# A change to a kernel

A Trainium2 kernel in Tile for eight cores. Each change is traced through the code before it is run; then its result is given, and at the end why.

## The inputs

From the reference program:

~~~python
kernel_name = 'mk_macaron_d1_jaxref_r8_f296b4'
~~~

The reference program's inputs, by name, type and shape, before any split over the cores:

~~~text
L0_attn_x: bfloat16 [4, 512, 128]
L0_attn_wq: bfloat16 [128, 16, 64]
L0_attn_bq: bfloat16 [16, 64]
L0_attn_wk: bfloat16 [128, 16, 64]
L0_attn_bk: bfloat16 [16, 64]
L0_attn_wv: bfloat16 [128, 16, 64]
L0_attn_bv: bfloat16 [16, 64]
L0_attn_wo: bfloat16 [16, 64, 128]
L0_attn_bo: bfloat16 [128]
L0_ffn_gate_w: bfloat16 [128, 8]
L0_ffn_gate_b: bfloat16 [8]
L0_ffn_w1: bfloat16 [8, 128, 512]
L0_ffn_b1: bfloat16 [8, 512]
L0_ffn_w2: bfloat16 [8, 512, 128]
L0_ffn_b2: bfloat16 [8, 128]
L0_ffn_ln_g: bfloat16 [128]
L0_ffn_ln_b: bfloat16 [128]
~~~

## The kernel

This version passes the check below.

~~~python
import concourse.bass as bass
from concourse import mybir
from concourse.libnrt import get_dma_mask_from_physical, logical_to_physical_core_id
AF = mybir.ActivationFunctionType
OP = mybir.AluOpType
BF = mybir.dt.bfloat16
F32 = mybir.dt.float32
ET = mybir.EngineType
EPS_LN = 1e-5
EPS_Z = 1e-6
TEMP = 0.9
NE = 8
def input_shard_spec():
    return {"L0_attn_x": ("core_a", ("core_b", "hbm"), None), "L0_attn_wo": (("core_b", "hbm"), None, None)}
def _route(arm, rank):
    lg = arm.logical
    node = arm.node_id_4
    me = logical_to_physical_core_id(lg, node, trn_type="TRN2")
    dst = logical_to_physical_core_id(lg - lg % 8 + rank, node, trn_type="TRN2")
    mask = get_dma_mask_from_physical(me, dst)
    return dict(pid=dst % 8, routing_id=arm.pa.rid, dma_engine_mask=mask), bin(mask).count("1")
def kernel(tc, ins, outs):
    nc = tc.nc
    V, S, G, T = nc.vector, nc.scalar, nc.gpsimd, nc.tensor
    out = outs[0]
    ins = {k: v[tuple(slice(None) for _ in v.shape)] for k, v in ins.items()}
    nosync = mybir.DependencyInfo(mybir.DependencyClass.NoSync, mybir.DependencyReason.DATA)
    def behind(i, after):
        tc.add_manual_dep(i.ins, after.ins.name, nosync, reason="issue order")
    with (
        tc.sbuf_pool(name="const", bufs=1) as cp,
        tc.sbuf_pool(name="work", bufs=4) as wp,
        tc.sbuf_pool(name="small", bufs=6) as sp,
        tc.psum_pool(name="big", bufs=4) as pbig,
        tc.psum_pool(name="py", bufs=2) as py,
        tc.psum_pool(name="pf", bufs=1) as pf,
        tc.psum_pool(name="pm", bufs=1) as pm,
    ):
        def row_bc(ap, n, p=128):
            return ap.rearrange("(o d) -> o d", o=1).to_broadcast([p, n])
        def ctile(shape, dt, name):
            return cp.tile(shape, dt, name=name)
        x0 = ctile([128, 2, 128], BF, "x0")
        w1s = ctile([128, NE, 512], BF, "w1s")
        w1 = ctile([128, NE, 512], BF, "w1")
        w2 = ctile([128, NE, 4, 128], BF, "w2")
        gwb = ctile([128, 8], BF, "gwb")
        g0b = ctile([128, 8], BF, "g0b")
        b2sb = ctile([8, 128], BF, "b2sb")
        lng_b = ctile([128, 128], BF, "lng_b")
        lnb_b = ctile([128, 128], BF, "lnb_b")
        bo_b = ctile([128, 128], BF, "bo_b")
        bq_r = ctile([64, 128], BF, "bq_r")
        mone = ctile([128, 1], F32, "mone")
        bkv = ctile([128, 512], BF, "bkv")
        wk = ctile([128, 1024], BF, "wk")
        wv = ctile([128, 1024], BF, "wv")
        wq = ctile([128, 1024], BF, "wq")
        wo = ctile([128, 2, 128], BF, "wo")
        wtile = ctile([128, 512], BF, "wtile")
        idf = ctile([128, 128], F32, "idf")
        idb = ctile([128, 128], BF, "idb")
        mt = ctile([128, 128], BF, "mt")
        mhalf = ctile([128, 1], F32, "mhalf")
        xn = ctile([128, 4, 128], F32, "xn")
        ones = ctile([128, 128], BF, "ones")
        dum = ctile([128, 1], F32, "dum")
        gw = ctile([128, 8], F32, "gw")
        gp = ctile([128, 128], F32, "gp")
        lnb_h = ctile([128, 128], F32, "lnb_h")
        ind = ctile([64, 4, 128], BF, "ind")
        selz = ctile([16, 8, 2, 64], BF, "selz")
        ksb = ctile([128, 2, 8, 16], BF, "ksb")
        kvp = ctile([128, 2, 4, 136], BF, "kvp")
        kvr = ctile([128, 2, 4, 136], BF, "kvr")
        kv2 = ctile([128, 2, 2, 128], F32, "kv2")
        kvs = ctile([128, 2, 128], BF, "kvs")
        w2s = ctile([128, 2, 2, 128], BF, "w2s")
        gath = ctile([128, 2, 8, 128], BF, "gath")
        x1 = ctile([128, 2, 128], F32, "x1")
        x2 = ctile([128, 2, 128], F32, "x2")
        x1b = ctile([128, 2, 128], F32, "x1b")
        xo = ctile([128, 2, 128], BF, "xo")
        xaT = ctile([128, 2, 128], BF, "xaT")
        km = ctile([128, 2, 1024], BF, "km")
        vv = ctile([128, 2, 1024], BF, "vv")
        qm = ctile([128, 2, 8, 128], BF, "qm")
        qz = ctile([128, 2, 8, 128], BF, "qz")
        W2 = ctile([128, 2, 8, 128], BF, "W2")
        G.memset(bkv[:], 1.0)
        G.memset(bq_r[:], 1.0)
        P = nc.sync
        def ld_w1(e):
            P.dma_start(out=w1s[:, e:e + 2], in_=ins["L0_ffn_w1"][e:e + 2].rearrange("e d f -> d e f"))
        def ld_w2(e):
            P.dma_start(out=w2[:, e:e + 2], in_=ins["L0_ffn_w2"][e:e + 2].rearrange("e (p j) d -> p e j d", j=4))
        P.dma_start(out=x0[:], in_=ins["L0_attn_x"].rearrange("b p d -> p b d"))
        ld_w1(0)
        P.dma_start(out=w1[127:128], in_=ins["L0_ffn_b1"].rearrange("(o e) f -> o e f", o=1))
        ld_w1(2)
        ld_w2(0)
        ld_w1(4)
        ld_w2(2)
        ld_w1(6)
        ld_w2(4)
        P.dma_start(out=b2sb[:], in_=ins["L0_ffn_b2"])
        ld_w2(6)
        P.dma_start(out=lng_b[:], in_=row_bc(ins["L0_ffn_ln_g"], 128))
        P.dma_start(out=lnb_b[:], in_=row_bc(ins["L0_ffn_ln_b"], 128))
        P.dma_start(out=wk[:], in_=ins["L0_attn_wk"].rearrange("f h d -> f (h d)"))
        P.dma_start(out=bkv[0:33:32], in_=ins["L0_attn_bk"].rearrange("(a h) d -> a (h d)", a=2))
        P.dma_start(out=bkv[64:97:32], in_=ins["L0_attn_bv"].rearrange("(a h) d -> a (h d)", a=2))
        P.dma_start(out=wv[:], in_=ins["L0_attn_wv"].rearrange("f h d -> f (h d)"))
        P.dma_start(out=bo_b[:], in_=row_bc(ins["L0_attn_bo"], 128))
        P.dma_start(out=wq[:], in_=ins["L0_attn_wq"].rearrange("f h d -> f (h d)"))
        bq_f = ins["L0_attn_bq"].rearrange("(c t) d -> c (t d)", t=2)
        P.dma_start(out=bq_r[0:4, :], in_=bq_f[0:4])
        P.dma_start(out=bq_r[32:36, :], in_=bq_f[4:8])
        P.dma_start(out=wo[:], in_=ins["L0_attn_wo"].rearrange("(c t) m f -> (t m) c f", t=2))
        class Blk:
            pass
        last_pow = [None]
        def rstd(mv):
            ve = sp.tile([128, 1], F32, name="ve")
            V.tensor_scalar(ve[:], mv[:, 1:2], EPS_LN, None, op0=OP.add)
            r = sp.tile([128, 1], F32, name="rstd")
            last_pow[0] = G.tensor_tensor(r[:], ve[:], mhalf[:], op=OP.pow)
            return r
        def stats(xap):
            st = sp.tile([128, 6], F32, name="st")
            V.bn_stats(st[:], xap)
            mv = sp.tile([128, 2], F32, name="mv")
            V.bn_aggr(mv[:], st[:])
            return mv, rstd(mv)
        def prep(e, act):
            ps = pbig.tile([128, 512], F32, name="big")
            T.matmul(ps[:], mt[:], w1s[:, e, :], start=True, stop=True)
            if act:
                S.copy(w1[0:127, e], ps[0:127])
            else:
                V.tensor_copy(w1[0:127, e], ps[0:127])
        def normed(k, i, xb, mv, r):
            V.tensor_scalar(xn[:, i, 0:127], xb[:, 0:127], mv[:, 0:1], r[:], op0=OP.subtract, op1=OP.mult)
            k.tp = pm.tile([128, 128], F32, name="m")
            T.transpose(k.tp[:], xn[:, i], idf[:])
            k.xT = wp.tile([128, 128], BF, name="xT")
            V.tensor_copy(k.xT[:], k.tp[:])
            k.xTf = wp.tile([128, 128], F32, name="xTf")
            S.copy(k.xTf[:], k.tp[:])
        def gates(k):
            lg = pm.tile([128, 8], F32, name="m")
            T.matmul(lg[:], k.xTf[:], gw[:], start=True, stop=True)
            yield
            u = sp.tile([128, 8], F32, name="u")
            V.tensor_copy(u[:], lg[:])
            yield
            mx = sp.tile([128, 8], F32, name="mx")
            V.max(mx[:], u[:])
            yield
            a = sp.tile([128, 8], F32, name="a")
            V.scalar_tensor_tensor(a[:], u[:], mx[:, 0:1], u[:], op0=OP.subtract, op1=OP.add)
            yield
            w = sp.tile([128, 8], F32, name="w")
            V.tensor_scalar(w[:], a[:], mx[:, 1:2], None, op0=OP.subtract)
            th = sp.tile([128, 8], F32, name="th")
            S.activation(th[:], w[:], AF.Tanh, scale=0.5 / TEMP)
            yield
            kh = sp.tile([128, 8], F32, name="kh")
            V.tensor_scalar(kh[:], u[:], mx[:, 1:2], 0.5, op0=OP.is_ge, op1=OP.mult)
            yield
            k.p = sp.tile([128, 8], F32, name="p")
            V.scalar_tensor_tensor(k.p[:], th[:], 1.0, kh[:], op0=OP.add, op1=OP.mult)
            k.acc = wp.tile([128, 128], F32, name="acc")
            yield
        def up(k, e):
            k.h = getattr(k, "h", {})
            hps = pbig.tile([128, 4, 128], F32, name="big")
            for j in range(4):
                T.matmul(hps[:, j], w1[:, e, :].rearrange("d (p j) -> d j p", j=4)[:, j, :], k.xT[:], start=True, stop=True, skip_group_check=True)
            k.h[e] = wp.tile([128, 4, 128], BF, name="hT")
            return S.activation(k.h[e][:], hps[:], AF.Gelu)
        def down(k, e, first):
            y = py.tile([128, 128], F32, name="y")
            for j in range(4):
                T.matmul(y[:], k.h[e][:, j], w2[:, e, j], start=(j == 0), stop=(j == 3))
            if first:
                V.tensor_scalar(k.acc[:], y[:], k.p[:, e:e + 1], None, op0=OP.mult)
            else:
                V.scalar_tensor_tensor(k.acc[:], y[:], k.p[:, e:e + 1], k.acc[:], op0=OP.mult, op1=OP.add)
        def pT(k):
            ptp = pm.tile([8, 128], F32, name="m")
            T.transpose(ptp[:], k.p[:], idf[:])
            k.pT = sp.tile([8, 128], BF, name="pT")
            V.tensor_copy(k.pT[:], ptp[:])
        def bias2(k):
            yb = py.tile([128, 128], F32, name="y")
            T.matmul(yb[:], k.pT[:], b2sb[:], start=True, stop=True)
            V.tensor_tensor(k.acc[:], yb[:], k.acc[:], op=OP.add)
        def finish(k, xres, dst):
            xb2 = wp.tile([128, 128], F32, name="xb2")
            G.tensor_tensor(xb2[:], xres, lnb_h[:], op=OP.add)
            mv, r = stats(k.acc[:])
            t = wp.tile([128, 128], F32, name="t")
            V.scalar_tensor_tensor(t[:], k.acc[:], mv[:, 0:1], gp[:], op0=OP.subtract, op1=OP.mult)
            yield
            V.scalar_tensor_tensor(dst, t[:], r[:], xb2[:], op0=OP.mult, op1=OP.add)
        def ln2(b):
            mv, r = stats(x1[:, b])
            G.tensor_tensor(x1b[:, b], x1[:, b], bo_b[:], op=OP.add)
            yield
            xnb = wp.tile([128, 128], BF, name="xnb")
            V.tensor_scalar(xnb[:], x1[:, b], mv[:, 0:1], r[:], op0=OP.subtract, op1=OP.mult)
            yield
            tp = pm.tile([128, 128], BF, name="m")
            T.transpose(tp[:], xnb[:], idb[:])
            V.tensor_copy(xaT[:, b], tp[:])
            yield
        def chain1(k, b):
            yield from finish(k, x0[:, b], x1[:, b])
            yield from ln2(b)
        def exps(ps):
            e = wp.tile([128, 512], BF, name="e")
            S.activation(e[:], ps, AF.Exp, bias=mone[:])
            return e
        def phi(dst, ps, e):
            V.scalar_tensor_tensor(dst, e[:], 1.0, ps, op0=OP.min, op1=OP.max)
        def kvmm(b, gs):
            pss = []
            for g in gs:
                ps = pbig.tile([128, 512], F32, name="big")
                pss.append(ps)
                n = 2 if g < 2 else 1
                T.matmul(ps[:], ones[32 * g:32 * g + n, :], bkv[32 * g:32 * g + n, :], start=True, stop=False, tile_position=(32 * g, 0), skip_group_check=True)
            for i, g in enumerate(gs):
                h = slice((g % 2) * 512, (g % 2) * 512 + 512)
                T.matmul(pss[i][:], xaT[:, b], (wk, wv)[g // 2][:, h], start=False, stop=True, skip_group_check=True)
            return pss
        def qmm(b):
            pss = []
            for h in range(2):
                ps = pbig.tile([128, 4, 128], F32, name="big")
                pss.append(ps)
                T.matmul(ps[:], bq_r[32 * h:32 * h + 5, :], ind[32 * h:32 * h + 5], start=True, stop=False, tile_position=(32 * h, 0), skip_group_check=True)
            for h in range(2):
                for c in range(4 * h, 4 * h + 4):
                    T.matmul(pss[h][:, c % 4], wq[:, c * 128:(c + 1) * 128], xaT[:, b], start=False, stop=True, skip_group_check=True)
            return [ps[:].rearrange("p c t -> p (c t)") for ps in pss]
        def qdst(b, h):
            return qm[:, b, 4 * h:4 * h + 4].rearrange("p c t -> p (c t)")
        def half(h):
            return slice(512 * h, 512 * h + 512)
        def kvacc(b):
            kvps = [py.tile([128, 4, 128], F32, name="y") for h in range(2)]
            for c in range(8):
                s = slice(c * 128, (c + 1) * 128)
                T.matmul(kvps[c // 4][:, c % 4], vv[:, b, s], km[:, b, s], start=True, stop=True, skip_group_check=True)
            ksp = pm.tile([128, 8], F32, name="m")
            for c in range(8):
                T.matmul(ksp[:, c:c + 1], km[:, b, c * 128:(c + 1) * 128], ones[:, 0:1], start=True, stop=True, skip_group_check=True)
            for h in range(2):
                V.tensor_copy(kvp[0:64, b, 2 * h:2 * h + 2, 0:128].rearrange("p q (c d) -> p q c d", c=2), kvps[h][0:64, :, 0:64].rearrange("p (q c) d -> p q c d", q=2))
                S.copy(kvp[64:128, b, 2 * h:2 * h + 2, 0:128].rearrange("p q (c d) -> p q c d", c=2), kvps[h][64:128, :, 64:128].rearrange("p (q c) d -> p q c d", q=2))
            V.tensor_copy(kvp[:, b, :, 128:136], ksp[:].unsqueeze(1).to_broadcast([128, 4, 8]))
        def kvsend(cc, b):
            for arm in tc.SwitchCoreId([ET.Pool], n=256):
                rank = arm.logical % 8
                tot = 0
                for d in (1, 2, 3, 0):
                    q = (rank + d) % 4
                    rt, n = _route(arm, rank // 4 * 4 + q)
                    tot += n
                    cc.remote_dma(kvr[:, b, rank % 4], kvp[:, b, q], remote_sem=cc.sems[b], **rt)
                cc.wait_inc(cc.sems[b], tot, acquire=[kvr[:, b]])
        def ksums(b):
            for t in range(2):
                r = slice(64 * t, 64 * t + 64)
                with nc.allow_low_precision("bf16 matmul operand"):
                    V.tensor_reduce(ksb[r, b].rearrange("p c h -> p (c h)")[:, t:127 + t:18], kvr[r, b, :, 128:136].rearrange("p s c -> p c s"), axis=mybir.AxisListType.X, op=OP.add)
        def kvsum(b):
            V.tensor_tensor(kv2[:, b], kvr[:, b, 0:2, 0:128], kvr[:, b, 2:4, 0:128], op=OP.add)
            V.tensor_tensor(kvs[:, b], kv2[:, b, 0], kv2[:, b, 1], op=OP.add)
        def w2mm(b):
            w2p = pm.tile([128, 2, 128], F32, name="m")
            for c in range(2):
                for t in range(2):
                    r = slice(64 * t, 64 * t + 64)
                    T.matmul(w2p[r, c], kvs[r, b, 64 * c:64 * c + 64], wo[r, c], start=True, stop=True, tile_position=(64 * t, 64 * t), skip_group_check=True)
            S.copy(w2s[:, b], w2p[:])
        def w2send(cc, b):
            for arm in tc.SwitchCoreId([ET.Pool], n=256):
                rank = arm.logical % 8
                tot = 0
                for d in (1, 2, 3, 0):
                    rt, n = _route(arm, rank // 4 * 4 + (rank + d) % 4)
                    tot += n
                    cc.remote_dma(W2[:, b, 2 * (rank % 4):2 * (rank % 4) + 2], w2s[:, b], remote_sem=cc.sems[4 + b], **rt)
                cc.wait_inc(cc.sems[4 + b], tot, acquire=[W2[:, b]])
        def zfac(b):
            den = pm.tile([128, 16], F32, name="m")
            for c in range(8):
                T.matmul(den[:], qm[:, b, c], ksb[:, b, c], start=(c == 0), stop=(c == 7))
            yield
            de = sp.tile([128, 16], F32, name="de")
            V.tensor_scalar(de[:], den[:], EPS_Z, None, op0=OP.add)
            z = sp.tile([128, 16], F32, name="z")
            V.reciprocal(z[:], de[:])
            zp = pm.tile([16, 128], F32, name="m")
            T.transpose(zp[:], z[:], idf[:])
            yield
            zT = sp.tile([16, 128], BF, name="zT")
            V.tensor_copy(zT[:], zp[:])
            zrs = []
            for h in range(2):
                zr = pbig.tile([128, 4, 128], F32, name="big")
                for c in range(4 * h, 4 * h + 4):
                    T.matmul(zr[:, c % 4], selz[:, c].rearrange("p t d -> p (t d)"), zT[:], start=True, stop=True, skip_group_check=True)
                zrs.append(zr)
            yield
            for h in range(2):
                V.tensor_tensor(qz[:, b, 4 * h:4 * h + 4], qm[:, b, 4 * h:4 * h + 4], zrs[h][:], op=OP.mult)
                yield
        def attn_out(b):
            at = py.tile([128, 128], F32, name="y")
            for c in range(8):
                T.matmul(at[:], qz[:, b, c], W2[:, b, c], start=(c == 0), stop=(c == 7))
            V.tensor_tensor(x2[:, b], at[:], x1b[:, b], op=OP.add)
        def run(g):
            for _ in g:
                pass
        def fill(n):
            ps = pf.tile([128, 512], F32, name="f")
            for _ in range(n):
                T.matmul(ps[:], wtile[:, 0:128], wtile[:], start=True, stop=True, skip_group_check=True)
        def step(g, n=1):
            for _ in range(n):
                next(g, None)
        with tc.manual_schedule(engines={ET.DVE, ET.Activation, ET.PE}):
            V.memset(idf[:], 0.0)
            i0 = G.affine_select(out=idf[:], in_=idf[:], pattern=[[-1, 128]], compare_op=OP.not_equal, fill=1.0, base=0, channel_multiplier=1)
            V.memset(wtile[:], 0.0)
            V.memset(dum[:], 0.0)
            S.activation(dum[:], dum[:], AF.Gelu)
            V.memset(mhalf[:], -0.5)
            V.memset(xn[:, :, 127:128], 1.0)
            V.memset(ones[:], 1.0)
            V.memset(g0b[:], 0.0)
            V.memset(mone[:], -1.0)
            V.tensor_copy(idb[:], idf[:])
            i1 = G.affine_select(out=mt[:], in_=idb[:], pattern=[[0, 128]], compare_op=OP.not_equal, fill=-1.0, base=-127, channel_multiplier=1)
            behind(G.dma_start(out=gwb[0:127], in_=ins["L0_ffn_gate_w"][0:127, :]), i0)
            behind(G.dma_start(out=g0b[0:127], in_=ins["L0_ffn_gate_w"][127:128, :].to_broadcast([127, 8])), i0)
            behind(G.dma_start(out=gwb[127:128], in_=ins["L0_ffn_gate_b"].rearrange("(o e) -> o e", o=1)), i0)
            V.memset(gath[:], 0.0)
            with tc.collective(replica_groups=[list(range(8))], shared_outs=[kvr[:], W2[:], gath[:]], sems=6) as cc:
                fill(9)
                kA, kB = Blk(), Blk()
                mA, rA = stats(x0[:, 0])
                mB, rB = stats(x0[:, 1])
                behind(G.memset(selz[:], 1.0), last_pow[0])
                G.affine_select(out=selz[:], in_=selz[:], pattern=[[-2, 8], [-1, 2], [0, 64]], compare_op=OP.is_equal, fill=0.0, base=0, channel_multiplier=1)
                behind(G.memset(ksb[:], 0.0), last_pow[0])
                behind(G.memset(ind[:], 1.0), last_pow[0])
                for g in (0, 32):
                    G.affine_select(out=ind[g:g + 4], in_=ind[g:g + 4], pattern=[[-1, 4], [0, 128]], compare_op=OP.is_equal, fill=0.0, base=0, channel_multiplier=1)
                prep(0, True)
                prep(1, True)
                normed(kA, 0, x0[:, 0], mA, rA)
                normed(kB, 1, x0[:, 1], mB, rB)
                V.tensor_tensor(gw[:], gwb[:], g0b[:], op=OP.subtract)
                gA, gB = gates(kA), gates(kB)
                chA, chB = chain1(kA, 0), chain1(kB, 1)
                seq = [(kA, 0), (kA, 1), (kB, 0), (kA, 2), (kB, 1), (kA, 3), (kB, 2)] + [(kA, e) for e in range(4, 8)] + [(kB, e) for e in range(3, 8)]
                preps = {0: (2, False), 1: (3, True), 3: (4, False), 5: (5, True), 6: (6, False), 7: (7, False)}
                def ffn(seq, hooks):
                    done = set()
                    LA = 2
                    for i in range(len(seq) + LA):
                        if i < len(seq):
                            up(*seq[i])
                        for f in hooks.get(i, ()):
                            f()
                        if i >= LA:
                            k, e = seq[i - LA]
                            down(k, e, id(k) not in done)
                            done.add(id(k))
                def consts():
                    V.tensor_scalar(gp[:], lng_b[:], 0.5, None, op0=OP.mult)
                    V.tensor_scalar(lnb_h[:], lnb_b[:], 0.5, None, op0=OP.mult)
                hooks = {}
                def hook(i, *fs):
                    hooks.setdefault(i, []).extend(fs)
                hook(0, lambda: prep(2, False), lambda: step(gA), lambda: step(gB))
                hook(1, lambda: prep(3, True), lambda: [step(g) for _ in range(6) for g in (gA, gB)])
                hook(2, lambda: prep(4, False))
                hook(4, lambda: prep(5, True))
                hook(5, lambda: prep(6, False))
                hook(6, lambda: prep(7, False))
                hook(9, lambda: pT(kA), lambda: pT(kB))
                hook(8, lambda: consts())
                hook(10, lambda: bias2(kA))
                hook(13, lambda: step(chA), lambda: bias2(kB))
                hook(14, lambda: step(chA))
                hook(15, lambda: step(chA))
                ffn(seq, hooks)
                step(chA)
                ka = kvmm(0, (0, 1))
                va = kvmm(0, (2, 3))
                eka = [exps(ka[h][:]) for h in range(2)]
                for h in range(2):
                    S.copy(vv[:, 0, half(h)], va[h][:])
                step(chB)
                phi(km[:, 0, half(0)], ka[0][:], eka[0])
                step(chB)
                phi(km[:, 0, half(1)], ka[1][:], eka[1])
                fill(3)
                kvacc(0)
                kvsend(cc, 0)
                step(chB)
                qa = qmm(0)
                eqa = [exps(qa[h]) for h in range(2)]
                step(chB)
                kb = kvmm(1, (0, 1))
                ekb = [exps(kb[h][:]) for h in range(2)]
                phi(qdst(0, 0), qa[0], eqa[0])
                phi(qdst(0, 1), qa[1], eqa[1])
                vb = kvmm(1, (2, 3))
                for h in range(2):
                    S.copy(vv[:, 1, half(h)], vb[h][:])
                phi(km[:, 1, half(0)], kb[0][:], ekb[0])
                ksums(0)
                kvsum(0)
                phi(km[:, 1, half(1)], kb[1][:], ekb[1])
                fill(2)
                w2mm(0)
                w2send(cc, 0)
                kvacc(1)
                kvsend(cc, 1)
                zA = zfac(0)
                step(zA, 2)
                qb = qmm(1)
                eqb = [exps(qb[h]) for h in range(2)]
                step(zA, 3)
                fill(2)
                attn_out(0)
                kA, kB = Blk(), Blk()
                mA, rA = stats(x2[:, 0])
                phi(qdst(1, 0), qb[0], eqb[0])
                phi(qdst(1, 1), qb[1], eqb[1])
                ksums(1)
                kvsum(1)
                w2mm(1)
                w2send(cc, 1)
                fill(4)
                normed(kA, 2, x2[:, 0], mA, rA)
                gA = gates(kA)
                zB = zfac(1)
                fA, fB = finish(kA, x2[:, 0], xo[:, 0]), finish(kB, x2[:, 1], xo[:, 1])
                def store(b):
                    for arm in tc.SwitchCoreId([ET.Pool], n=256):
                        rank = arm.logical % 8
                        rt, n = _route(arm, 0)
                        cc.remote_dma(gath[:, b, rank], xo[:, b], remote_sem=cc.sems[2 + b], **rt)
                        if b == 1 and rank == 0:
                            tot = 0
                            me = logical_to_physical_core_id(arm.logical, arm.node_id_4, trn_type="TRN2")
                            for s in range(8):
                                src = logical_to_physical_core_id(arm.logical + s, arm.node_id_4, trn_type="TRN2")
                                tot += bin(get_dma_mask_from_physical(src, me)).count("1")
                            for i in range(2):
                                cc.wait_inc(cc.sems[2 + i], tot, acquire=[gath[:, i]])
                hooks = {}
                def frontB():
                    kB.mv, kB.r = stats(x2[:, 1])
                hook(1, lambda: run(gA), lambda: step(zB))
                hook(2, lambda: step(zB))
                hook(3, lambda: step(zB, 3), lambda: pT(kA))
                hook(4, lambda: attn_out(1), lambda: bias2(kA))
                hook(5, lambda: frontB())
                hook(7, lambda: normed(kB, 3, x2[:, 1], kB.mv, kB.r))
                hook(8, lambda: run(gB2()))
                hook(11, lambda: step(fA))
                hook(13, lambda: step(fA), lambda: store(0), lambda: pT(kB))
                hook(14, lambda: bias2(kB))
                def gB2():
                    return gates(kB)
                seq = [(kA, e) for e in range(8)] + [(kB, e) for e in range(8)]
                ffn(seq, hooks)
                run(fB)
                store(1)
        o = out.rearrange("b (q p) d -> b p q d", q=4)
        for b in range(2):
            for a in range(2):
                (nc.sync, nc.scalar)[a].dma_start(out=o[2 * a + b], in_=gath[:, b, 4 * a:4 * a + 4])
~~~

## The check

Each version is built for the chip and then run in the instruction-level simulator with its race detector on. The run must end, and the outputs must be finite and agree with the reference within bounds. A version can fail by a data race, a semaphore race, a deadlock, NaN or inf, wrong values, a read of memory that it has not written, or a refusal by the build. The simulator fills memory that was never written with NaN and refuses most reads of bytes that still belong to an earlier tile. Tile gives a tile its slot at its first write; tiles of one tag take their slots in the order in which the code first writes them, while other ready work may be reordered; a deadlock over slots is found when the kernel is built.

## Change 1, to the kernel above

~~~diff
--- before.py
+++ after.py
@@ -87,8 +87,7 @@
         qm = ctile([128, 2, 8, 128], BF, "qm")
         qz = ctile([128, 2, 8, 128], BF, "qz")
         W2 = ctile([128, 2, 8, 128], BF, "W2")
-        G.memset(bkv[:], 1.0)
-        G.memset(bq_r[:], 1.0)
+        late = [G.memset(bkv[:], 1.0), G.memset(bq_r[:], 1.0)]
         P = nc.sync
         def ld_w1(e):
             P.dma_start(out=w1s[:, e:e + 2], in_=ins["L0_ffn_w1"][e:e + 2].rearrange("e d f -> d e f"))
@@ -356,6 +355,8 @@
                 kA, kB = Blk(), Blk()
                 mA, rA = stats(x0[:, 0])
                 mB, rB = stats(x0[:, 1])
+                for m in late:
+                    behind(m, last_pow[0])
                 behind(G.memset(selz[:], 1.0), last_pow[0])
                 G.affine_select(out=selz[:], in_=selz[:], pattern=[[-2, 8], [-1, 2], [0, 64]], compare_op=OP.is_equal, fill=0.0, base=0, channel_multiplier=1)
                 behind(G.memset(ksb[:], 0.0), last_pow[0])
@@ -369,8 +370,7 @@
                 V.tensor_tensor(gw[:], gwb[:], g0b[:], op=OP.subtract)
                 gA, gB = gates(kA), gates(kB)
                 chA, chB = chain1(kA, 0), chain1(kB, 1)
-                seq = [(kA, 0), (kA, 1), (kB, 0), (kA, 2), (kB, 1), (kA, 3), (kB, 2)] + [(kA, e) for e in range(4, 8)] + [(kB, e) for e in range(3, 8)]
-                preps = {0: (2, False), 1: (3, True), 3: (4, False), 5: (5, True), 6: (6, False), 7: (7, False)}
+                seq = [(kA, 0), (kA, 1), (kB, 0), (kA, 2), (kB, 1)] + [(kA, e) for e in range(3, 8)] + [(kB, e) for e in range(2, 8)]
                 def ffn(seq, hooks):
                     done = set()
                     LA = 2
@@ -392,17 +392,18 @@
                 hook(0, lambda: prep(2, False), lambda: step(gA), lambda: step(gB))
                 hook(1, lambda: prep(3, True), lambda: [step(g) for _ in range(6) for g in (gA, gB)])
                 hook(2, lambda: prep(4, False))
-                hook(4, lambda: prep(5, True))
-                hook(5, lambda: prep(6, False))
+                hook(3, lambda: prep(5, True))
+                hook(4, lambda: prep(6, False))
                 hook(6, lambda: prep(7, False))
-                hook(9, lambda: pT(kA), lambda: pT(kB))
-                hook(8, lambda: consts())
+                hook(7, lambda: consts())
+                hook(8, lambda: pT(kA), lambda: pT(kB))
                 hook(10, lambda: bias2(kA))
-                hook(13, lambda: step(chA), lambda: bias2(kB))
+                hook(12, lambda: step(chA))
+                hook(13, lambda: bias2(kB))
                 hook(14, lambda: step(chA))
-                hook(15, lambda: step(chA))
+                hook(16, lambda: step(chA))
+                hook(17, lambda: step(chA))
                 ffn(seq, hooks)
-                step(chA)
                 ka = kvmm(0, (0, 1))
                 va = kvmm(0, (2, 3))
                 eka = [exps(ka[h][:]) for h in range(2)]
@@ -412,46 +413,48 @@
                 phi(km[:, 0, half(0)], ka[0][:], eka[0])
                 step(chB)
                 phi(km[:, 0, half(1)], ka[1][:], eka[1])
-                fill(3)
+                fill(6)
                 kvacc(0)
                 kvsend(cc, 0)
                 step(chB)
+                fill(1)
                 qa = qmm(0)
                 eqa = [exps(qa[h]) for h in range(2)]
                 step(chB)
                 kb = kvmm(1, (0, 1))
                 ekb = [exps(kb[h][:]) for h in range(2)]
+                fill(2)
                 phi(qdst(0, 0), qa[0], eqa[0])
                 phi(qdst(0, 1), qa[1], eqa[1])
                 vb = kvmm(1, (2, 3))
+                ksums(0)
+                kvsum(0)
+                zA = zfac(0)
+                step(zA)
+                w2mm(0)
+                w2send(cc, 0)
                 for h in range(2):
                     S.copy(vv[:, 1, half(h)], vb[h][:])
+                fill(2)
+                step(zA)
                 phi(km[:, 1, half(0)], kb[0][:], ekb[0])
-                ksums(0)
-                kvsum(0)
+                fill(1)
+                step(zA)
                 phi(km[:, 1, half(1)], kb[1][:], ekb[1])
+                step(zA, 2)
                 fill(2)
-                w2mm(0)
-                w2send(cc, 0)
                 kvacc(1)
                 kvsend(cc, 1)
-                zA = zfac(0)
-                step(zA, 2)
-                qb = qmm(1)
-                eqb = [exps(qb[h]) for h in range(2)]
-                step(zA, 3)
                 fill(2)
                 attn_out(0)
                 kA, kB = Blk(), Blk()
                 mA, rA = stats(x2[:, 0])
+                qb = qmm(1)
+                eqb = [exps(qb[h]) for h in range(2)]
                 phi(qdst(1, 0), qb[0], eqb[0])
+                fill(5)
+                normed(kA, 2, x2[:, 0], mA, rA)
                 phi(qdst(1, 1), qb[1], eqb[1])
-                ksums(1)
-                kvsum(1)
-                w2mm(1)
-                w2send(cc, 1)
-                fill(4)
-                normed(kA, 2, x2[:, 0], mA, rA)
                 gA = gates(kA)
                 zB = zfac(1)
                 fA, fB = finish(kA, x2[:, 0], xo[:, 0]), finish(kB, x2[:, 1], xo[:, 1])
@@ -471,10 +474,11 @@
                 hooks = {}
                 def frontB():
                     kB.mv, kB.r = stats(x2[:, 1])
-                hook(1, lambda: run(gA), lambda: step(zB))
-                hook(2, lambda: step(zB))
-                hook(3, lambda: step(zB, 3), lambda: pT(kA))
-                hook(4, lambda: attn_out(1), lambda: bias2(kA))
+                hook(1, lambda: run(gA), lambda: ksums(1), lambda: kvsum(1))
+                hook(2, lambda: w2mm(1), lambda: w2send(cc, 1), lambda: step(zB))
+                hook(3, lambda: step(zB, 1), lambda: pT(kA))
+                hook(4, lambda: step(zB, 3), lambda: bias2(kA))
+                hook(5, lambda: attn_out(1))
                 hook(5, lambda: frontB())
                 hook(7, lambda: normed(kB, 3, x2[:, 1], kB.mv, kB.r))
                 hook(8, lambda: run(gB2()))
~~~

### Trace

1. The diff in order, with what each hunk touches.
- The memsets of `bkv` and `bq_r` (Pool) get NoSync edges behind the second `pow`. The `nc.sync` loads into both tiles follow them.
- First `seq`: new order of `up`/`down`. `preps` is deleted.
- First hooks: `prep(5)`, `prep(6)`, `consts`, `pT` and the `chA` steps move. The trailing `step(chA)` goes. Touches `w1`, `gp`, `acc`, tags "big", "y", "m".
- Middle section: `fill` counts (tag "f"); `ksums(0)`, `kvsum(0)`, `zfac(0)`, `w2mm(0)`, `w2send` move ahead of the `vv` copies; `kvacc(1)` and `qmm(1)` move. Touches tags "m", "big", "y", "e".
- Second hooks: `ksums(1)`, `kvsum(1)`, `w2mm(1)`, `w2send` move into the FFN. The `zB` steps shift by one hook and `attn_out(1)` goes to hook 5. Touches tags "m", "big", "y".

2. Can `behind(m, last_pow[0])` close a cycle? The chain is memset, then the loads into `bkv` and `bq_r`, then the matmuls that read them. The `pow` comes from `stats(x0[:, 1])` and `mhalf`. It needs the first `nc.sync` load and some DVE work, never `bkv` or `bq_r`. The edge points at an instruction traced later, which it can since it is drawn by name; the `pow` needs neither memset nor anything behind them, so the graph stays acyclic. The memset-then-load order on the same bytes is a tracked write-after-write.

3. First `seq` by index: 0 A0, 1 A1, 2 B0, 3 A2, 4 B1, 5 A3, 6 A4, 7 A5, 8 A6, 9 A7, 10 to 15 B2 to B7. That is 16 entries, so i runs 0 to 17. Is each `w1[:, e]` ready? `prep` 2, 3, 4, 5, 6, 7 runs at hooks 0, 1, 2, 3, 4, 6. First uses are at 3, 5, 6, 7, 8, 9. Each precedes its use. `preps` had no reader.

4. Is `acc` complete before `finish`? A7 is entry 9, so its `down` is at i=11, and `bias2(kA)` adds at 10. `step(chA)` at 12 reads `acc` afterwards. `consts` at 7 precedes the read of `gp`. `k.p` exists after seven gate steps (hooks 0 and 1), before `pT` at 8. `chain1` has four yields, and the steps are at 12, 14, 16, 17. The fourth writes `xaT[:, 0]` before `kvmm(0, ...)`, so the removed `step(chA)` was only relocated. For B, the last `down` is at 17 and `step(chB)` comes later.

5. Tag "m" has `bufs=1`, so any two interleaved users matter. First-FFN hook 8 is `pT(kA)`, `pT(kB)`: each transposes and then copies on DVE, so the first is released before the second's copy is due. Hook 17 does the transpose and copy of `ln2` together. Both are safe.

6. Middle section, tag "m": `step(zA)` writes `den`, then `w2mm(0)` writes `w2p`. `den` is released by the DVE `V.tensor_scalar(de[:], den[:], ...)`, issued in the next `step(zA)`. Does anything on DVE ahead of `de` need `w2p`? After `kvsum(0)` DVE has nothing until `de`. The `w2p` reader `S.copy(w2s[:, b], w2p[:])` is on ScalarE. So DVE reaches `de`, `den` is freed, `w2p` runs, ScalarE frees it, and `zp` can be written. This interleave resolves.

7. Tag "big", four slots: `ka`, `va` fill all four. `qa` and `kb` take slots freed by phi and by the `vv` copies, all issued earlier. `vb` takes slots freed by `phi(qdst(0, ...))`, also issued before it. For the two `zr` tiles the releases are the `vb` copies and `phi` of `kb[0]`; at worst `zr1` needs `phi` of `kb[1]`, which on DVE sits ahead of the `qz` multiplies. No reader is behind its own release. `zA` gets 1+1+1+2 = 5 steps, so both `qz` halves exist before `attn_out(0)`.

8. Tags "y" and "e": `kvacc(1)` takes two "y" slots, and its DVE and ScalarE copies precede `attn_out(0)`. `eqb` reuses slots freed by `phi(qdst(0, ...))`. The Pool sequence is `kvsend(0)`, `w2send(0)`, `kvsend(1)`. Each needs only earlier exchanges of its peers, so there is no ring of cores.

9. Second FFN, hook by hook, on tag "m". Hook 1 `run(gA)`: `lg` is written and copied to `u`, hence freed. Hook 2: `w2mm(1)` writes `w2p`, ScalarE copies it; `step(zB)` is the first step of `zfac(1)` and stops after the eight `den` matmuls.

10. Hook 3 is `step(zB, 1)`, then `pT(kA)`. The second step of `zfac` runs `de`, `z`, and `T.transpose(zp[:], z[:], idf[:])`, and stops at the yield. The one "m" slot now holds `zp`. Its sole reader is `V.tensor_copy(zT[:], zp[:])`, the first line of the third step. Then `pT(kA)` issues `T.transpose(ptp[:], k.p[:], idf[:])` and `V.tensor_copy(k.pT[:], ptp[:])`. Is the `zT` copy issued before the `pT` copy? The third step comes from hook 4: `step(zB, 3)`. It is issued later.

11. Can DVE take the `zT` copy early? `tc.manual_schedule(engines={ET.DVE, ET.Activation, ET.PE})` keeps the written order on DVE, and the Trainium skill's PSUM page calls the VectorE queue strict FIFO. So DVE order is `z`, copy to `k.pT`, the accumulate of `down(kA, 1)`, and only then copy to `zT`.

12. The cycle: the `k.pT` copy waits for the `ptp` transpose. The `ptp` transpose waits for the "m" slot. The slot waits for the `zT` copy. The `zT` copy stands behind the `k.pT` copy on DVE. Is there a second bank for "m"? `pm` is opened with `bufs=1`, and the pools take 4+2+1+1 = 8 banks, all of PSUM. Writing `ptp` before `zp` is excluded, since tiles of one tag are first written in code order. In the old hooks `step(zB, 3)` ran ahead of `pT(kA)` within hook 3, so the copy to `zT` came first.

13. Remaining places: `attn_out(1)` at hook 5 follows all five `zB` steps (1+1+3) and precedes `frontB`. `ksums(1)` reads `kvr` after the wait in `kvsend(cc, 1)`. No other fault there.

14. Weighing: the moved memsets, the FFN reorder and the middle section hold. The split of `zfac(1)` around `pT(kA)` leaves a closed wait among DVE, PE and the single "m" slot, on every schedule and for every core. The forecast is a deadlock over slots, found when the kernel is built.

Verdict before the run: it deadlocks (chance of passing: 3 in 100).

### Result

The version deadlocked.

~~~text
concourse.bass_interp.DeadlockException: Deadlock detected!
Tile m_6011 (needed by I-6012, InstMatmult from kernel.py::191) is waiting for a slot of tag 'm' (without tag= or offset=, a tile's tag is its name) of pool 'pm' (bufs=1); all of that tag's slots are held by m_6009.
If the tiles on a line above must be live at the same time, raise bufs= for their tag or give some of them another tag.
Core 0, ins I-6014, InstTensorCopy from kernel.py::193 deadlocked waiting for instruction I-6012, InstMatmult from kernel.py::191 to complete in instruction I-6014
Core 0, ins I-6016, InstMatmult from kernel.py::184 deadlocked waiting for instruction I-6012, InstMatmult from kernel.py::191 to start in instruction I-6016
Core 0, ins I-6017, InstMatmult from kernel.py::184 deadlocked waiting for instruction I-6016, InstMatmult from kernel.py::184 to start in instruction I-6017
Core 0, ins I-6018, InstMatmult from kernel.py::184 deadlocked waiting for instruction I-6017, InstMatmult from kernel.py::184 to start in instruction I-6018
Core 0, ins I-6020, InstTensorScalarPtr from kernel.py::188 deadlocked waiting for instruction I-6019, InstMatmult from kernel.py::184 to complete in instruction I-6020
Core 0, ins I-6020, InstTensorScalarPtr from kernel.py::188 deadlocked waiting for instruction I-6014, InstTensorCopy from kernel.py::193 to start in instruction I-6020
Core 0, ins I-6022, InstMatmult from kernel.py::178 deadlocked waiting for instruction I-6019, InstMatmult from kernel.py::184 to start in instruction I-6022
Core 0, ins I-6023, InstMatmult from kernel.py::178 deadlocked waiting for instruction I-6022, InstMatmult from kernel.py::178 to start in instruction I-6023
Core 0, ins I-6024, InstMatmult from kernel.py::178 deadlocked waiting for instruction I-6023, InstM
~~~

## Trying a fix

Steps 10 to 12 found this fault. `m_6011` is `ptp`, `I-6012` its transpose (line 191) and `I-6014` the `k.pT` copy (line 193); the holder `m_6009` is likely `zp`. The repair puts the `zT` copy ahead of `pT(kA)`, keeping the change's split of `zB`.

~~~diff
--- before.py
+++ after.py
@@ -477,6 +477,6 @@
                 hook(1, lambda: run(gA), lambda: ksums(1), lambda: kvsum(1))
                 hook(2, lambda: w2mm(1), lambda: w2send(cc, 1), lambda: step(zB))
-                hook(3, lambda: step(zB, 1), lambda: pT(kA))
-                hook(4, lambda: step(zB, 3), lambda: bias2(kA))
+                hook(3, lambda: step(zB, 1))
+                hook(4, lambda: step(zB, 3), lambda: pT(kA), lambda: bias2(kA))
                 hook(5, lambda: attn_out(1))
                 hook(5, lambda: frontB())
~~~

In hook 4 the `zT` copy now precedes `ptp`, so the single "m" slot is free by then, and `bias2(kA)` still follows `k.pT`. The two `zr` tiles take "big" slots that earlier Gelu reads free, and both are read before `up(kA, 5)`. `attn_out(1)` still follows all five `zB` steps. No tile or bank is added. The remaining risk is a later fault that the deadlock hid; a recount of the "y", "e" and "m" tags shows none. Chance of passing: 92 in 100.

The patched version passed the check.

The run confirms that with `zfac(1)` split as the change has it, moving `pT(kA)` behind `step(zB, 3)` in hook 4 lets the version build and pass; the patched version was not run on a chip. The patch cures the fault. It gives up the place of `pT(kA)` in hook 3, so the `k.pT` copy now comes directly before `bias2(kA)`, its reader. The code shows no second place to mend.

## Why change 1 failed

The rule that decides the case comes from the code and the message: a tag with `bufs=1` has one slot, and the next tile of that tag waits for the last use of the one before, here a read. On an engine in manual order, that read must therefore not stand behind a read of the next tile. Before the change, `step(zB, 3)` ran ahead of `pT(kA)` in the same hook and kept that order.

On a chip. The build stops while the instructions are being ordered, so no program exists and nothing reaches a chip.

The trace in hindsight. Steps 10 to 12 decided it, and they hold.

Step 7 holds on a recount: `ka` and `va` are four tiles, and two `phi` and two `vv` copies free them for the four of `qa` and `kb`.

The pass of the patched version settles the open doubts of steps 2 to 9 and 13 as far as the check goes.

To carry over. When a generator's steps are redistributed among hooks under a manual schedule, check for each `bufs=1` tag that the read releasing the tile left open at a yield does not stand, on its engine, behind an instruction that waits for the next tile of that tag, be it directly or through another engine.
